# A change to a kernel

A Trainium2 kernel in Tile for eight cores. Each change is traced through the code before it is run; then its result is given, and at the end why.

## The inputs

From the reference program:

~~~python
kernel_name = 'mk_metaformer_d1_conv_nchw512_r2_ff7dfa'
~~~

The reference program's inputs, by name, type and shape, before any split over the cores:

~~~text
x: bfloat16 [4, 256, 32, 32]
L0_conv_gn_gamma: bfloat16 [256]
L0_conv_gn_beta: bfloat16 [256]
L0_conv_qkv_w: bfloat16 [768, 256, 16]
L0_conv_qkv_b: bfloat16 [768]
L0_conv_proj_w: bfloat16 [256, 256, 5]
L0_conv_proj_b: bfloat16 [256]
~~~

## The kernel

This version passes the check below. Parts that the changes do not touch are left out, as marked.

~~~python
from contextlib import ExitStack
from itertools import chain
import concourse.bass as bass
import concourse.tile as tile
from concourse import mybir
from concourse.libnrt import PhysicalAddress, logical_to_physical_core_id, get_dma_mask_from_physical
BF = mybir.dt.bfloat16
F32 = mybir.dt.float32
I32 = mybir.dt.int32
ALU = mybir.AluOpType
ACTF = mybir.ActivationFunctionType
AX = mybir.AxisListType
POOL = mybir.EngineType.Pool
PEE = mybir.EngineType.PE
ACTE = mybir.EngineType.Activation
DVEE = mybir.EngineType.DVE
SAFE = 262144.0
L = 260
NV = 258
def input_shard_spec():
    return {
        "x": ("core_a", None, None, None),
        "L0_conv_qkv_w": (("core_b", "hbm"), None, None),
        "L0_conv_qkv_b": (("core_b", "hbm"),),
    }
def _phys(arm, rank):
    base = arm.logical - arm.logical % 8
    return logical_to_physical_core_id(base + rank, arm.node_id_4, trn_type="TRN2")
def _pick(mask, taken, n):
    got = [e for e in range(16) if (mask >> e) & 1 and not (taken >> e) & 1][:n]
    assert len(got) == n
    return sum(1 << e for e in got)
def kernel(tc, ins, outs):
# ... lines 34 to 42 left out
    V, S, P, T, Y = nc.vector, nc.scalar, nc.gpsimd, nc.tensor, nc.sync
# ... lines 44 to 50 left out
    ):
        S.preload_act_table_set("natural_log_exp_and_others")
        x_sb = []
        for b in range(2):
            xt = cp.tile([128, 2, 1024], BF, name=f"x{b}")
            x_sb.append(xt)
        def load_x(b):
            for ct in range(2):
                Y.dma_start(out=x_sb[b][:, ct, :], in_=xf[b, ct * 128:(ct + 1) * 128, :])
        load_x(0)
        wn = wp.tile([128, 256, 16], BF, name="wn")
        for ch in range(2):
            Y.dma_start(out=wn[:, ch * 128:(ch + 1) * 128, :], in_=qkv_w[0:128, ch * 128:(ch + 1) * 128, :])
        gb = cp.tile([128, 2, 2], BF, name="gb")
        Y.dma_start(out=gb[:, 0, :], in_=gam[:].rearrange("(t p) -> p t", p=128))
        Y.dma_start(out=gb[:, 1, :], in_=bet[:].rearrange("(t p) -> p t", p=128))
        wvn = wp.tile([128, 128, 16], BF, name="wvn")
# ... lines 68 to 70 left out
        qb16 = cp.tile([128, 2], BF, name="qb16")
# ... lines 72 to 74 left out
        pn = wp.tile([128, 2, 256, 5], BF, name="pn")
        for ot in range(2):
            Y.dma_start(out=pn[:, ot], in_=pw_d[ot * 128:(ot + 1) * 128, :, :])
        pb16 = cp.tile([1, 256], BF, name="pb16")
# ... lines 79 to 81 left out
        xq = cp.tile([128, 2, 2, 2, 128], BF, name="xq")
# ... lines 83 to 86 left out
        ones = cp.tile([128, 1], BF, name="ones")
        P.memset(ones[:], 1.0)
        gind = cp.tile([128, 16], BF, name="gind")
# ... lines 90 to 94 left out
        eps_t = cp.tile([128, 2], F32, name="eps_t")
        P.memset(eps_t[:, 0:1], 1e-5)
        P.memset(eps_t[:, 1:2], 1e-6)
        ident = cp.tile([128, 128], BF, name="ident")
# ... lines 99 to 101 left out
        eights = cp.tile([128, 32], BF, name="eights")
        P.memset(eights[:], 8.0)
        co_t = []
        for b in range(2):
            c = cp.tile([128, 8, 6], BF, name=f"co{b}")
            P.memset(c[:, :, 4], 0.0)
            co_t.append(c)
        exp_g = cp.tile([32, 256], F32, name="exp_g")
# ... lines 110 to 114 left out
        Z, QK, KZ, VT, HB = [], [], [], [], []
        for b in range(2):
            z = cp.tile([128, 4, 2, L], BF, name=f"z{b}")
# ... lines 118 to 120 left out
        gbf = cp.tile([128, 2, 2], F32, name="gbf")
        qbf = cp.tile([128, 2], F32, name="qbf")
        iab = cp.tile([128, 2, 64], BF, name="iab")
        code = cp.tile([128, 3, 16], F32, name="code")
        mask = cp.tile([128, 3], I32, name="mask")
        code2 = cp.tile([128, 2, 24], I32, name="code2")
        pb8 = cp.tile([1, 256], BF, name="pb8")
        lsel = cp.tile([128, 128], BF, name="lsel")
        for b in range(2):
            qk = cp.tile([128, 1024], BF, name=f"qk{b}")
            kz = cp.tile([128, 1024], BF, name=f"kz{b}")
            QK.append(qk)
            KZ.append(kz)
            vt = cp.tile([128, 8, 65], BF, name=f"vt{b}")
            VT.append(vt)
            HB.append([cp.tile([64, 516], BF, name=f"hb{b}{hf}") for hf in range(2)])
        hx = [[sp.tile([128, 2, 132], BF, name=f"hx{b}{hf}") for hf in range(2)] for b in range(2)]
        gath = sp.tile([128, 2, 2, 2, 8, 128], BF, name="gath")
        glate = sp.tile([24, 8, 128], BF, name="glate")
# ... lines 140 to 151 left out
        ci = cp.tile([128, 5, 16], I32, name="ci")
# ... lines 153 to 165 left out
        def clear():
            P.tensor_copy(out=qbf[:], in_=qb16[:])
            P.tensor_scalar(out=pb8[:], in0=pb16[:], scalar1=0.125, scalar2=None, op0=ALU.mult)
            P.memset(lsel[:], 0.0)
            P.memset(gath[:].rearrange("p b c t r f -> p (b c t r f)").bitcast(I32), 0)
            P.memset(glate[:].rearrange("p r f -> p (r f)").bitcast(I32), 0)
        wqk = wp.tile([128, 2, 9, 4, 128], BF, name="wqk")
        wv = wp.tile([128, 2, 9, 2, 128], BF, name="wv")
        pT = wp.tile([128, 2, 5, 256], BF, name="pT")
        def wq_tr(ct, b1):
            ps = pp.tile([128, 8, 128], BF, name="wtr", tag="cv", bufs=4)
            for b0 in range(2):
                for j in range(4):
                    k = 4 * j + 2 * b1 + b0
                    T.transpose(ps[:, b0 * 4 + j, :], wn[:, ct * 128:(ct + 1) * 128, k], ident[:])
            return ps
        def wq_ev(ct, b1, ps, eng):
            dst = wqk[:, ct, 6 * b1:6 * b1 + 3:2].rearrange("p i j o -> p i (j o)")
            sv = ps[:].rearrange("p (i j) o -> p i (j o)", i=2)
            if eng is S:
                S.copy(out=dst, in_=sv)
            else:
                V.tensor_copy(out=dst, in_=sv)
        def wq_comb(ct):
            w = wqk[:, ct].rearrange("p i j o -> p i (j o)")
            V.tensor_tensor(out=w[:, 1:8:6], in0=w[:, 0:7:6], in1=w[:, 2:9:6], op=ALU.add)
            V.tensor_tensor(out=w[:, 4], in0=w[:, 1], in1=w[:, 7], op=ALU.add)
        def wq_comb_p(ct, o, a, c, E=P):
            w = wqk[:, ct].rearrange("p i j o -> p i (j o)")
            E.tensor_tensor(out=w[:, o], in0=w[:, a], in1=w[:, c], op=ALU.add)
        def weights_v():
            for b1 in range(2):
                ps = pp.tile([128, 8, 128], BF, name="wvt", tag="s", bufs=2)
                for b0 in range(2):
                    for sl in range(4):
                        j = (sl // 2) + 2 * (sl % 2)
                        k = 4 * j + 2 * b1 + b0
                        T.transpose(ps[:, b0 * 4 + sl, :], wvn[:, :, k], ident[:])
                for b0 in range(2):
                    i = 6 * b1 + 2 * b0
                    dst = wv[:, :, i].rearrange("p t j (h o) -> p t (j h) o", h=2)
                    sv = ps[:, b0 * 4:b0 * 4 + 4].rearrange("p s (t o) -> p t s o", t=2)
                    S.copy(out=dst, in_=sv)
                yield
            for ct in range(2):
                w = wv[:, ct].rearrange("p i j o -> p i (j o)")
                V.tensor_tensor(out=w[:, 1:8:6], in0=w[:, 0:7:6], in1=w[:, 2:9:6], op=ALU.add)
                V.tensor_tensor(out=w[:, 3:6], in0=w[:, 0:3], in1=w[:, 6:9], op=ALU.add)
        def weights_p():
            for ct in range(2):
                for k0 in (0, 4):
                    ks = list(range(k0, min(k0 + 4, 5)))
                    ps = pp.tile([128, 8, 128], BF, name="wpt", tag="s", bufs=2)
                    for i, k in enumerate(ks):
                        for ot in range(2):
                            T.transpose(ps[:, i * 2 + ot, :], pn[:, ot, ct * 128:(ct + 1) * 128, k], ident[:])
                    n = len(ks)
                    S.copy(out=pT[:, ct, k0:k0 + n, :].rearrange("p k o -> p (k o)"),
                           in_=ps[:, 0:2 * n].rearrange("p a o -> p (a o)"))
                    yield
        class Norm:
            def __init__(self, b):
                self.b, self.xs, self.z = b, x_sb[b], Z[b]
                self.co = co_t[b]
                self.xsq = kp.tile([128, 2, 1024], BF, name="xsq", tag="xsq", bufs=2)
                self.me = kp.tile([128, 8], F32, name="me", tag="me")
                self.var = kp.tile([128, 8], F32, name="var", tag="var")
                self.r = kp.tile([128, 8], F32, name="r", tag="r")
                self.nmr = kp.tile([128, 8], F32, name="nmr", tag="nmr")
                self.gs = kp.tile([128, 8, 4, 16], BF, name="gs", tag="gs")
                self.gm = kp.tile([32, 2], F32, name="gm", tag="gm")
                self.gv = kp.tile([32, 1], F32, name="gv", tag="gv")
                self.ad = kp.tile([128, 2, 2], F32, name="ad", tag="ad")
            def sq(self, ct, E):
                i, o = self.xs[:, ct], self.xsq[:, ct]
                if E is S:
                    S.activation(out=o, in_=i, func=ACTF.Square)
                else:
                    E.tensor_tensor(out=o, in0=i, in1=i, op=ALU.mult)
            def pss_mm(self, q):
                if q == 0:
                    self.pss = pp.tile([128, 2, 8], F32, name="pss", tag="av", bufs=1)
                sr = (self.xs, self.xsq)[q]
                for j in range(8):
                    for ct in range(2):
                        T.matmul(self.pss[:, q, j:j + 1], lhsT=sr[:, ct, j * 128:(j + 1) * 128], rhs=ones[:],
                                 start=ct == 0, stop=ct == 1)
            def pst_mm(self, q):
                if q == 0:
                    self.pst = pp.tile([128, 8, 4, 16], F32, name="pst", tag="ptr", bufs=1)
                sr = (self.xs, self.xsq)[q]
                for j in range(8):
                    for ct in range(2):
                        T.matmul(self.pst[:, j, 2 * q + ct, :], lhsT=sr[:, ct, j * 128:(j + 1) * 128], rhs=gind[:],
                                 start=True, stop=True)
            def sums(self):
                sm = kp.tile([128, 2, 8], F32, name="sm", tag="sm", bufs=1)
                V.tensor_reduce(out=sm[:].rearrange("p q j -> p j q"),
                                in_=self.pst[:].rearrange("p j (q t) g -> p j q (t g)", q=2), axis=AX.X, op=ALU.add)
                self.pss = sm
            def stat(self):
                me, var = self.me, self.var
                V.tensor_scalar(out=me[:], in0=self.pss[:, 0], scalar1=1.0 / 256, scalar2=None, op0=ALU.mult)
                V.tensor_tensor(out=var[:], in0=me[:], in1=me[:], op=ALU.mult)
                ex = kp.tile([128, 8], F32, name="ex", tag="ex")
                V.tensor_scalar(out=ex[:], in0=self.pss[:, 1], scalar1=1.0 / 256, scalar2=1e-6, op0=ALU.mult,
                                op1=ALU.add)
                V.tensor_tensor(out=var[:], in0=ex[:], in1=var[:], op=ALU.subtract)
                S.activation(out=self.r[:], in_=var[:], func=ACTF.Ln)
                S.activation(out=self.r[:], in_=self.r[:], func=ACTF.Exp, scale=-0.5)
            def gs_ev(self):
                S.copy(out=self.gs[:], in_=self.pst[:])
            def co_a(self):
                V.tensor_copy(out=self.co[:, :, 0], in_=self.r[:])
                V.scalar_tensor_tensor(out=self.co[:, :, 2], in0=self.me[:], scalar=-1.0, in1=self.r[:],
                                       op0=ALU.mult, op1=ALU.mult)
            def co_b(self):
                co, r, nmr = self.co, self.r, self.nmr
                V.scalar_tensor_tensor(out=nmr[:], in0=self.me[:], scalar=-1.0, in1=r[:], op0=ALU.mult, op1=ALU.mult)
                V.tensor_tensor(out=co[:, :, 5], in0=r[:], in1=r[:], op=ALU.mult)
                V.tensor_tensor(out=co[:, :, 3], in0=nmr[:], in1=nmr[:], op=ALU.mult)
                V.scalar_tensor_tensor(out=co[:, :, 1], in0=nmr[:], scalar=2.0, in1=r[:], op0=ALU.mult, op1=ALU.mult)
            def prb_mm(self, hf, q):
                if hf == 0 and q == 0:
                    self.rb = kp.tile([128, 2, 1024], BF, name="rb", tag="rb", bufs=1)
                    self.u = kp.tile([128, 2, 1024], BF, name="u", tag="u", bufs=1)
                cv = hf == 1 and self.b == 0
                prb = pp.tile([128, 512], F32, name="prb", tag="cv" if cv else "s", bufs=4 if cv else 2)
                for jj in range(4):
                    j = hf * 4 + jj
                    T.matmul(prb[:, jj * 128:(jj + 1) * 128],
                             lhsT=self.co[:, j, 2 * q:2 * q + 1].to_broadcast([128, 128]),
                             rhs=ident[:], start=True, stop=True)
                return prb
            def rb_ev(self, hf, q, prb, E):
                o = self.rb[:, q, hf * 512:(hf + 1) * 512]
                if E is S:
                    S.copy(out=o, in_=prb[:])
                else:
                    V.tensor_copy(out=o, in_=prb[:])
            def pg_mm(self):
                self.pg = pp.tile([32, 2], F32, name="pg", tag="av", bufs=1)
                n = 0
                for j in range(8):
                    for lhsT, c in ((self.gs[:, j, 0:2, :].rearrange("p t g -> p (t g)"), 0), (eights[:], 2),
                                    (self.gs[:, j, 2:4, :].rearrange("p t g -> p (t g)"), 4)):
                        T.matmul(self.pg[:], lhsT=lhsT, rhs=self.co[:, j, c:c + 2], start=n == 0, stop=n == 23)
                        n += 1
            def uh(self, hf, q):
                sl = slice(hf * 512, hf * 512 + 512)
                V.tensor_tensor(out=self.u[:, :, sl], in0=(self.u if q else self.xs)[:, :, sl],
                                in1=self.rb[:, q, sl].unsqueeze(1).to_broadcast([128, 2, 512]),
                                op=ALU.add if q else ALU.mult)
            def gm_a(self):
                V.tensor_scalar(out=self.gm[:, 0:1], in0=self.pg[:, 0:1], scalar1=1.0 / 8192, scalar2=None, op0=ALU.mult)
                V.tensor_scalar(out=self.gm[:, 1:2], in0=self.pg[:, 1:2], scalar1=1.0 / 8192, scalar2=1e-5, op0=ALU.mult,
                                op1=ALU.add)
            def gm_b(self):
                V.tensor_tensor(out=self.gv[:], in0=self.gm[:, 0:1], in1=self.gm[:, 0:1], op=ALU.mult)
            def gm_c(self):
                V.tensor_tensor(out=self.gv[:], in0=self.gm[:, 1:2], in1=self.gv[:], op=ALU.subtract)
                S.activation(out=self.gv[:], in_=self.gv[:], func=ACTF.Ln)
                S.activation(out=self.gm[:, 1:2], in_=self.gv[:], func=ACTF.Exp, scale=-0.5)
            def pe_mm(self):
                self.pe = pp.tile([128, 2, 2], F32, name="pe", tag="av", bufs=1)
                for ct in range(2):
                    T.matmul(self.pe[:, ct, :], lhsT=exp_g[:, ct * 128:(ct + 1) * 128], rhs=self.gm[:],
                             start=True, stop=True)
            def ad_op(self):
                ad, pe = self.ad, self.pe
                V.tensor_tensor(out=ad[:, 0], in0=pe[:, :, 1], in1=gbf[:, 0], op=ALU.mult)
                V.tensor_tensor(out=ad[:, 1], in0=pe[:, :, 0], in1=ad[:, 0], op=ALU.mult)
                V.tensor_tensor(out=ad[:, 1], in0=gbf[:, 1], in1=ad[:, 1], op=ALU.subtract)
            def zz(self, ct, E, a, n):
                uv = self.u[:, ct].rearrange("p (n f) -> p f n", f=4)
                sc, bi = self.ad[:, 0, ct:ct + 1], self.ad[:, 1, ct:ct + 1]
                if E is S:
                    S.activation(out=self.z[:, a:a + n, ct, 2:258], in_=uv[:, 1 + a:1 + a + n], func=ACTF.Identity,
                                 scale=sc, bias=bi)
                elif a == 3:
                    E.tensor_scalar(out=self.z[:, 3, ct, 1:257], in0=uv[:, 0], scalar1=sc, scalar2=bi,
                                    op0=ALU.mult, op1=ALU.add)
                else:
                    E.tensor_scalar(out=self.z[:, a, ct, 2:258], in0=uv[:, 1 + a], scalar1=sc, scalar2=bi,
                                    op0=ALU.mult, op1=ALU.add)
        G = {}
        def pre(b):
            z = Z[b]
            g = kp.tile([128, 9, 2, L], BF, name="g", tag="g")
            f = kp.tile([128, 2, 2, L], BF, name="f", tag="f", bufs=1)
            G[b] = [g[:, i] if i != 4 else z[:, 3] for i in range(9)]
            def sub(o, a, c):
                V.tensor_tensor(out=o, in0=a, in1=c, op=ALU.subtract)
            def sh(a):
                return a[:, :, 1:L]
            def lo(a):
                return a[:, :, 0:L - 1]
            sub(g[:, 3], z[:, 2], z[:, 3])
            sub(f[:, 0], z[:, 0], z[:, 1])
            sub(g[:, 0], f[:, 0], g[:, 3])
            yield
            sub(lo(g[:, 6]), sh(f[:, 0]), lo(g[:, 3]))
            yield
            sub(g[:, 1], z[:, 1], z[:, 3])
            sub(lo(g[:, 7]), sh(z[:, 1]), lo(z[:, 3]))
            yield
            sub(lo(g[:, 5]), sh(z[:, 0]), lo(z[:, 3]))
            sub(f[:, 1], z[:, 2], z[:, 1])
            yield
            sub(lo(g[:, 2]), lo(f[:, 1]), lo(g[:, 5]))
            sub(lo(g[:, 8]), sh(f[:, 1]), lo(g[:, 5]))
            yield
        def conv_qk(b):
            O = {}
            for i0 in (0, 1, 2):
                m1 = pp.tile([128, 256], F32, name="m1", tag="cv", bufs=4)
                mA = pp.tile([128, 2, 256], F32, name="mA", tag="cv", bufs=4)
                order = ((0, mA[:, 0]), (2, mA[:, 1]), (1, m1[:]))
                if i0 != 0 or b == 1:
                    order = (order[2], order[0], order[1])
                s1 = kp.tile([128, 256], F32, name="s1", tag="s1", bufs=2)
                for n1, (i1, dst) in enumerate(order):
                    i = 3 * i1 + i0
                    n = 0
                    for ct in range(2):
                        for j in range(4):
                            T.matmul(dst, lhsT=wqk[:, ct, i, j, :], rhs=G[b][i][:, ct, j:j + 256],
                                     start=n == 0, stop=n == 7)
                            n += 1
                    if i1 == 1:
                        if i0 == 1:
                            S.activation(out=s1[:], in_=m1[:], func=ACTF.Identity, bias=qbf[:, 0:1])
                        else:
                            S.copy(out=s1[:], in_=m1[:])
                    if n1 != 2:
                        yield
                o = kp.tile([128, 2, 256], F32, name=f"o{i0}", tag=f"o{i0}", bufs=1)
                V.tensor_tensor(out=o[:], in0=mA[:], in1=s1[:].unsqueeze(1).to_broadcast([128, 2, 256]), op=ALU.add)
                O[i0] = o
                if i0 != 0:
                    a0 = i0 - 1
                    for half, dstt, E in ((0, QK[b], V), (1, KZ[b], V)):
                        ps = slice(half * 64, half * 64 + 64)
                        dv = dstt[0:64, :].rearrange("p (n a c) -> p c a n", a=2, c=2)[:, a0]
                        E.tensor_tensor(out=dv, in0=O[2 * a0][ps], in1=O[1][ps], op=ALU.add)
                yield
        VAB = {}
        def conv_v(b):
            vab = kp.tile([128, 1032], BF, name="vab", tag="vab")
            VAB[b] = vab
            O = {}
            for i0 in (1, 0, 2):
                mt = {}
                for i1 in (1, 0, 2):
                    i = 3 * i1 + i0
                    mt[i1] = pp.tile([128, NV], F32, name=f"mv{i1}", tag="cv", bufs=4)
                    n = 0
                    for ct in range(2):
                        for j in range(2):
                            T.matmul(mt[i1][:], lhsT=wv[:, ct, i, j, :], rhs=G[b][i][:, ct, j:j + NV],
                                     start=n == 0, stop=n == 3)
                            n += 1
                    if i1 == 1:
                        s1 = kp.tile([128, NV], F32, name="s1v", tag="s1", bufs=2)
                        o = kp.tile([128, 2, NV], F32, name=f"ov{i0}", tag=f"o{i0}", bufs=1)
                        O[i0] = o
                        if i0 == 1:
                            S.activation(out=s1[:], in_=mt[1][:], func=ACTF.Identity, bias=qbf[:, 1:2])
                        else:
                            S.copy(out=s1[:], in_=mt[1][:])
                    else:
                        V.tensor_tensor(out=o[:, i1 // 2], in0=mt[i1][:], in1=s1[:], op=ALU.add)
                    if i1 != 2:
                        yield
                if i0 != 1:
                    a0 = 0 if i0 == 0 else 1
                    dv = vab[:].rearrange("p (n a c) -> p c a n", a=2, c=2)[:, a0]
                    V.tensor_tensor(out=dv, in0=o[:], in1=O[1][:], op=ALU.add)
                yield
        SQ = {}
        def squares(b, a0):
            if a0 == 0:
                sq = kp.tile([128, 2, 1024], BF, name="sq", tag=("u", "rb")[b], bufs=1)
                SQ[b] = sq
            for q, a in ((0, QK[b]), (1, KZ[b])):
                o = SQ[b][:, q].rearrange("p (n a c) -> p c a n", a=2, c=2)[:, a0]
                i = a[:].rearrange("p (n a c) -> p c a n", a=2, c=2)[:, a0]
                if a0 == 0:
                    P.tensor_tensor(out=o, in0=i, in1=i, op=ALU.mult)
                else:
                    S.activation(out=o, in_=i, func=ACTF.Square)
        mxn = cp.tile([128, 2, 2], BF, name="mxn")
        flag = cp.tile([1, 1], I32, name="flag")
        def bound1(b):
            pn2 = pp.tile([128, 2, 8], F32, name="pn2", tag="av", bufs=1)
            for q in range(2):
                for j in range(8):
                    T.matmul(pn2[:, q, j:j + 1], lhsT=SQ[b][:, q, j * 128:(j + 1) * 128], rhs=ones[:],
                             start=True, stop=True)
            V.tensor_reduce(out=mxn[:, b], in_=pn2[:], axis=AX.X, op=ALU.max)
        def bound2():
            pr = pp.tile([1, 4, 128], F32, name="pr", tag="av", bufs=1)
            for i in range(4):
                T.matmul(pr[:, i, :], lhsT=mxn[:, i // 2, i % 2:i % 2 + 1], rhs=ident[:], start=True, stop=True)
            m4 = kp.tile([1, 2, 2], F32, name="m4", tag="m4")
            V.tensor_reduce(out=m4[:].rearrange("p a b -> p (a b)"), in_=pr[:], axis=AX.X, op=ALU.max)
            m2 = kp.tile([1, 2], F32, name="m2", tag="m2")
            V.tensor_tensor(out=m2[:], in0=m4[:, :, 0], in1=m4[:, :, 1], op=ALU.mult)
            m1 = kp.tile([1, 1], F32, name="mm", tag="mm")
            V.tensor_tensor(out=m1[:], in0=m2[:, 0:1], in1=m2[:, 1:2], op=ALU.max)
            V.tensor_scalar(out=flag[:], in0=m1[:], scalar1=SAFE, scalar2=None, op0=ALU.is_gt)
        def true_max():
            f = nc.values_load(flag[0:1, 0:1], engines=[PEE, DVEE], min_val=0, max_val=1,
                               skip_runtime_bounds_check_because="a comparison writes 0 or 1")
            with tc.If(f > 0):
                for b in range(2):
                    mh = kp.tile([128, 8, 2], F32, name="mh", tag="mh", bufs=1)
                    for t in range(8):
                        for h in range(2):
                            ps = pp.tile([128, 512], F32, name="fs", tag="s", bufs=2)
                            T.matmul(ps[:], lhsT=QK[b][:, t * 128:(t + 1) * 128], rhs=KZ[b][:, h * 512:(h + 1) * 512],
                                     start=True, stop=True)
                            V.tensor_reduce(out=mh[:, t, h:h + 1], in_=ps[:], axis=AX.X, op=ALU.max)
                    mb = kp.tile([128, 8], BF, name="mb", tag="mb", bufs=1)
                    V.tensor_reduce(out=mb[:], in_=mh[:], axis=AX.X, op=ALU.max)
                    for h in range(2):
                        pm = pp.tile([128, 512], F32, name="pm", tag="s", bufs=2)
                        for t in range(4):
                            V.tensor_copy(out=lsel[:, 64:65], in_=mb[:, h * 4 + t:h * 4 + t + 1])
                            T.matmul(pm[:, t * 128:(t + 1) * 128], lhsT=lsel[:], rhs=ident[:], start=True, stop=True)
                        V.tensor_scalar(out=QK[b][64:65, h * 512:(h + 1) * 512], in0=pm[64:65, :], scalar1=-1.0,
                                        scalar2=None, op0=ALU.mult)
        def vtrans(b):
            pv = pp.tile([128, 8, 64], F32, name="pv", tag="ptr", bufs=1)
            for s in range(8):
                T.matmul(pv[:, s, :], lhsT=VAB[b][:, s * 128:s * 128 + 128], rhs=iab[:, 0], start=True, stop=False)
                T.matmul(pv[:, s, :], lhsT=VAB[b][:, s * 128 + 8:s * 128 + 136], rhs=iab[:, 1], start=False, stop=True)
            V.tensor_copy(out=VT[b][:, :, 0:64], in_=pv[:])
        PT = {}
        def scores(b, hf):
            pt = kp.tile([128, 8, 512], BF, name="pt", tag="pt", bufs=3)
            PT[b, hf] = pt
            for s in range(8):
                late = (b == 1 or hf == 1 and s > 4) and s % 2 == 1
                ps = pp.tile([128, 512], F32, name="sc", tag="cv" if late else "s", bufs=4 if late else 2)
                T.matmul(ps[:], lhsT=KZ[b][:, s * 128:(s + 1) * 128], rhs=QK[b][:, hf * 512:(hf + 1) * 512],
                         start=True, stop=True)
                S.activation(out=pt[:, s, :], in_=ps[:], func=ACTF.Exp, scale=0.125)
                yield
        def attend(b, hf):
            pt = PT[b, hf]
            pa = pp.tile([128, 4, 65], F32, name="pa", tag="av", bufs=1)
            for t in range(4):
# ... lines 519 to 521 left out
                if t < 3:
                    yield
            rec = kp.tile([128, 4], F32, name="rec", tag="rec")
            V.reciprocal(out=rec[:], in_=pa[:, :, 64])
            ht = kp.tile([128, 4, 64], BF, name="ht", tag="ht")
            V.tensor_tensor(out=ht[:], in0=pa[:, :, 0:64], in1=rec[:].unsqueeze(2).to_broadcast([128, 4, 64]),
                            op=ALU.mult)
            yield
            ph = pp.tile([64, 512], BF, name="ph", tag="ptr", bufs=1)
            for t in range(4):
                T.transpose(ph[:, t * 128:(t + 1) * 128], ht[:, t, :], ident[:])
            V.tensor_copy(out=HB[b][hf][:, 2:514], in_=ph[:])
            if hf == 0:
                V.tensor_copy(out=HB[b][1][:, 0:2], in_=ph[:, 510:512])
            yield
        def extra(b):
            pe2 = pp.tile([128, 8, 2], F32, name="pe2", tag="ptr", bufs=1)
            for s in range(8):
                T.matmul(pe2[:, s, :], lhsT=KZ[b][:, s * 128:(s + 1) * 128], rhs=QK[b][:, 512:514], start=True, stop=True)
            pt2 = kp.tile([128, 8, 2], BF, name="pt2", tag="pt2", bufs=1)
            S.activation(out=pt2[:], in_=pe2[:], func=ACTF.Exp, scale=0.125)
            yield
            pa2 = pp.tile([2, 65], F32, name="pa2", tag="ptr", bufs=1)
            for s in range(8):
                T.matmul(pa2[:], lhsT=pt2[:, s, :], rhs=VT[b][:, s, :], start=s == 0, stop=s == 7)
            rec2 = kp.tile([2, 1], F32, name="rec2", tag="rec2", bufs=1)
            V.reciprocal(out=rec2[:], in_=pa2[:, 64:65])
            ht2 = kp.tile([2, 64], BF, name="ht2", tag="ht2", bufs=1)
            V.tensor_scalar(out=ht2[:], in0=pa2[:, 0:64], scalar1=rec2[:], scalar2=None, op0=ALU.mult)
            yield
            ph2 = pp.tile([64, 2], BF, name="ph2", tag="ptr", bufs=1)
            T.transpose(ph2[:], ht2[:], ident[0:2, 0:2])
            V.tensor_copy(out=HB[b][0][:, 514:516], in_=ph2[:])
            yield
        RES = {}
        def resid(b):
            res = kp.tile([128, 2, 256], F32, name="res", tag="res", bufs=1)
            rr = kp.tile([128, 2, 4], F32, name="rr", tag="rr")
            pxp = pp.tile([128, 2, 256], BF, name="pxp", tag=("ptr", "av")[b], bufs=1)
            px = kp.tile([128, 2, 256], BF, name="px", tag="px")
            for tt in range(2):
                for ct in range(2):
                    T.transpose(pxp[:, tt, ct * 128:(ct + 1) * 128], xq[:, ct, b, tt, :], ident[:])
            V.tensor_copy(out=px[:], in_=pxp[:])
            yield
            for tt in range(2):
                bs = kp.tile([128, 6], F32, name="bs", tag="bs")
                V.bn_stats(out=bs[:], in_=px[:, tt])
                V.bn_aggr(out=rr[:, tt, 0:2], in_=bs[:])
            S.activation(out=rr[:, :, 2], in_=rr[:, :, 1], func=ACTF.Ln, bias=eps_t[:, 1:2])
            S.activation(out=rr[:, :, 2], in_=rr[:, :, 2], func=ACTF.Exp, scale=-0.5)
            yield
            V.scalar_tensor_tensor(out=rr[:, :, 3], in0=rr[:, :, 0], scalar=-1.0, in1=rr[:, :, 2],
                                   op0=ALU.mult, op1=ALU.mult)
            V.tensor_scalar(out=rr[:, :, 2], in0=rr[:, :, 2], scalar1=1.0, scalar2=None, op0=ALU.add)
            for tt in range(2):
                V.tensor_scalar(out=res[:, tt], in0=px[:, tt], scalar1=rr[:, tt, 2:3], scalar2=rr[:, tt, 3:4],
                                op0=ALU.mult, op1=ALU.add)
            yield
            hl = kp.tile([128, 2, 2, 256], BF, name="hl", tag="hl")
            RES[b] = hl
            V.tensor_copy(out=hl[:, 0], in_=res[:])
            V.tensor_tensor(out=hl[:, 1], in0=res[:], in1=hl[:, 0], op=ALU.subtract)
            yield
        PO = {}
        GRP = [(0, (0,)), (0, (1,)), (1, (0,)), (1, (1,))]
        def proj(g):
            b, hfs = GRP[g]
            po = pp.tile([128, len(hfs), 256], F32, name="po", tag="cv", bufs=4)
            PO[g] = po
            for tt, hf in enumerate(hfs):
                T.matmul(po[:, tt, :], lhsT=eights[0:1, 0:1].to_broadcast([1, 128]), rhs=pb8[0:1, :], start=tt == 0,
                         stop=False, skip_group_check=True)
                for i in range(2):
                    T.matmul(po[:, tt, :], lhsT=ident[:], rhs=RES[b][:, i, hf, :], start=False, stop=False,
                             skip_group_check=True)
            yield
            for tt, hf in enumerate(hfs):
                n = 0
                for ct in range(2):
                    for k in range(5):
                        T.matmul(po[:, tt, :], lhsT=hx[b][hf][:, ct, k:k + 128], rhs=pT[:, ct, k, :],
                                 start=False, stop=n == 9, skip_group_check=True)
                        n += 1
                    yield
        OG = {}
        def ffn(g):
# ... lines 609 to 611 left out
            def tl(shape, dt, name):
                return kp.tile(shape, dt, name=name, tag=name, bufs=2)
# ... lines 614 to 617 left out
            V.bn_aggr(out=mv[:], in_=bs[:])
            S.activation(out=rr[:], in_=mv[:, 1:2], func=ACTF.Ln, bias=eps_t[:, 0:1])
            S.activation(out=rr[:], in_=rr[:], func=ACTF.Exp, scale=-0.5)
            nr = tl([128, 2], F32, "nr")
            nn = tl([128, 64], F32, "nn")
# ... lines 623 to 625 left out
            V.tensor_scalar(out=nr[:, 0:1], in0=rr[:], scalar1=1.0, scalar2=None, op0=ALU.add)
            yield
            hp = tl([128, 4], F32, "hp")
            fl = tl([128, 2], I32, "fl")
# ... lines 630 to 642 left out
            o16 = tl([128, 256], BF, "o16")
            S.activation(out=o16[:], in_=t[:, 0], func=ACTF.Identity, scale=nr[:, 0:1], bias=nr[:, 1:2])
            rg = tl([128, 24], BF if split else F32, "rgs" if split else "rg")
            S.activation(out=rg[:], in_=t[:, 0, 64:88], func=ACTF.Identity, scale=nr[:, 0:1], bias=nr[:, 1:2])
            sh = tl([128, 3], I32, "sh")
            V.tensor_tensor(out=sh[:, 0:1], in0=ix[:, 0:1], in1=ix[:, 1:2], op=ALU.bitwise_or)
# ... lines 649 to 657 left out
            if split:
                dg = tl([128, 128], BF, "dg")
                S.activation(out=dg[:], in_=ident[:], func=ACTF.Copy, scale=act[:, 0:1])
            else:
                e = tl([128, 24], BF, "e")
                V.tensor_tensor(out=e[:], in0=eq[:, 0], in1=eq[:, 1], op=ALU.add)
                V.scalar_tensor_tensor(out=o16[:, 64:88], in0=e[:], scalar=act[:, 0:1], in1=rg[:], op0=ALU.mult,
                                       op1=ALU.add)
            yield
            og = tl([128, 2, 1, 128], BF, "og")
            ol = tl([24, 1, 128], BF, "ol") if split else None
            OG[g] = og, ol
            pf = pp.tile([128, 2, 128], BF, name="pf", tag="ptr", bufs=1)
            for ct in range(2):
                T.transpose(pf[:, ct], o16[:, ct * 128:(ct + 1) * 128], ident[:])
            S.copy(out=og[:, :, 0], in_=pf[:])
            yield
            if not split:
                return
            pl = pp.tile([24, 128], F32, name="pl", tag="av", bufs=1)
# ... lines 678 to 680 left out
            V.tensor_copy(out=ol[:, 0], in_=pl[:])
            yield
        if True:
            def send_h(g):
# ... lines 685 to 702 left out
            def send_o(g, late):
# ... lines 704 to 706 left out
                for arm in tc.SwitchCoreId([POOL]):
# ... lines 708 to 712 left out
                        parts = [(og[:, tt], glate[:, r, :]) for tt, hf in enumerate(hfs)]
                    else:
                        parts = [(og[:, ct, tt], gath[:, b, ct, hf, r, :]) for ct in range(2) for tt, hf in enumerate(hfs)]
                    tr, taken = [], 0
                    for sr, dst in parts:
                        mm = _pick(m, taken, bin(m).count("1") // len(parts))
                        taken |= mm
                        tr.append(bass.RemoteDMATransfer(
                            dma_engine_mask=mm, src=sr,
                            dst=bass.Dst(dst, rid=pa.rid, pnc=pa.pnc, write_sem=sem.sem)))
                    cc.remote_dma_fused(tr)
                    if r == 0:
                        tot = sum(bin(get_dma_mask_from_physical(_phys(arm, s), pd)).count("1") for s in range(8))
                        cc.wait_inc(sem, tot, acquire=[glate[:]] if late else [gath[:, b, :, hf] for hf in hfs])
            def store(g, c0, c1, eng):
                b, hfs = GRP[g]
                for hf in hfs:
                    ov = out.rearrange("(a b) c h w -> b c a (h w)", a=2)[b, c0:c1, :, hf * 512:hf * 512 + 512]
                    if (c0, c1) == (64, 88):
                        sv = glate[:]
                    else:
                        sv = gath[c0 % 128:(c1 - 1) % 128 + 1, b, c0 // 128, hf]
                    eng.dma_start(out=ov, in_=sv.rearrange("p (a q) f -> p a (q f)", a=2))
            def run(g):
                for _ in g:
                    pass
            def step(g, n=1):
                for _ in range(n):
                    next(g, None)
            def warm(n):
                w = pp.tile([128, 512], F32, name="warm", tag="cv", bufs=4)
                for i in range(n):
                    T.matmul(w[:], lhsT=ident[:], rhs=x_sb[0][:, 0, 0:512], start=True, stop=True)
            A, B = Norm(0), Norm(1)
            p0, p1 = pre(0), pre(1)
            with tc.manual_schedule(engines={PEE, DVEE, ACTE, POOL}):
                A.sq(0, V)
                A.sq(1, V)
                A.pss_mm(0)
                A.pss_mm(1)
                A.pst_mm(0)
                A.pst_mm(1)
                A.stat()
                A.gs_ev()
                A.co_a()
                b00 = A.prb_mm(0, 0)
                b01 = A.prb_mm(0, 1)
                b10 = A.prb_mm(1, 0)
                b11 = A.prb_mm(1, 1)
                A.co_b()
                A.rb_ev(0, 0, b00, S)
                A.rb_ev(0, 1, b01, S)
                A.rb_ev(1, 0, b10, S)
                A.rb_ev(1, 1, b11, S)
                A.pg_mm()
                A.uh(0, 0)
                A.uh(0, 1)
                A.gm_a()
                A.uh(1, 0)
                A.gm_b()
                A.gm_c()
                w00 = wq_tr(0, 0)
                wq_ev(0, 0, w00, S)
                A.pe_mm()
                w10 = wq_tr(1, 0)
                A.uh(1, 1)
                A.ad_op()
                for ct in range(2):
                    A.zz(ct, S, 0, 2)
                    A.zz(ct, P, 2, 1)
                    A.zz(ct, V, 3, 1)
                w01 = wq_tr(0, 1)
                w11 = wq_tr(1, 1)
                wq_ev(1, 0, w10, V)
                wq_ev(0, 1, w01, S)
                wq_ev(1, 1, w11, S)
                B.sq(0, P)
                step(p0)
                warm(3)
                wq_comb_p(0, 3, 0, 6)
                wq_comb_p(1, 3, 0, 6)
                step(p0)
                B.sq(1, S)
                clear()
                wq_comb(0)
                wq_comb(1)
                run(p0)
                wq_comb_p(0, 5, 2, 8, V)
                wq_comb_p(1, 5, 2, 8, V)
            with tc.manual_schedule(engines={PEE}), ExitStack() as stack:
                wvg = weights_v()
                c0, c1 = conv_qk(0), conv_qk(1)
                step(c0, 3)
                B.pst_mm(0)
                B.pst_mm(1)
                B.sums()
                B.gs_ev()
                B.stat()
                B.co_a()
                step(c0)
                bb = [B.prb_mm(0, 0), B.prb_mm(0, 1)]
                B.rb_ev(0, 0, bb[0], S)
                B.rb_ev(0, 1, bb[1], S)
                B.co_b()
                step(c0)
                bb = [B.prb_mm(1, 0), B.prb_mm(1, 1)]
                B.rb_ev(1, 0, bb[0], S)
                B.rb_ev(1, 1, bb[1], S)
                B.uh(0, 0)
                B.uh(0, 1)
                B.pg_mm()
                B.gm_a()
                B.gm_b()
                B.gm_c()
                B.uh(1, 0)
                B.uh(1, 1)
                cc = stack.enter_context(tc.collective(replica_groups=[list(range(8))], sems=9,
                                                       shared_outs=[t[:] for t in (*hx[0], *hx[1], gath, glate)]))
                step(c0)
                B.pe_mm()
                B.ad_op()
                for ct in range(2):
                    B.zz(ct, S, 0, 3)
                    B.zz(ct, V, 3, 1)
                step(p1, 3)
                run(c0)
                run(p1)
                wpg = weights_p()
                r0, r1 = resid(0), resid(1)
                squares(0, 0)
                squares(0, 1)
                step(c1)
                step(wvg)
                step(c1)
                step(wvg)
                step(c1)
                step(wvg)
                step(wpg)
                step(c1)
                step(wpg)
                step(c1)
                run(wpg)
                step(c1)
                squares(1, 0)
                step(c1, 2)
                run(c1)
                squares(1, 1)
                bound1(0)
                v0, v1 = conv_v(0), conv_v(1)
                step(v0, 5)
                bound1(1)
                step(v0)
                bound2()
                run(v0)
                step(v1, 2)
                vtrans(0)
                true_max()
                bg = chain(scores(0, 0), scores(0, 1), scores(1, 0), scores(1, 1))
                a0, a1, a2, a3 = attend(0, 0), attend(0, 1), attend(1, 0), attend(1, 1)
                ex0, ex1 = extra(0), extra(1)
                f0, f1, f2, f3 = ffn(0), ffn(1), ffn(2), ffn(3)
                q0, q1, q2, q3 = proj(0), proj(1), proj(2), proj(3)
                step(r0)
                step(r1)
                step(bg, 2)
                for i in range(7):
                    step(v1)
                    step(bg, 1 + i % 2)
                    step(r0 if i < 3 else r1)
                    if i in (2, 4, 6):
                        step(ex0)
                step(bg)
                step(a0, 2)
                step(bg)
                step(a0, 2)
                step(bg)
                vtrans(1)
                step(bg)
                run(a0)
                send_h(0)
                step(bg)
                step(a1, 2)
                step(bg)
                step(a1, 2)
                step(bg, 2)
                step(ex1)
                run(a1)
                send_h(1)
                step(bg)
                step(q0)
                step(ex1)
                step(bg, 2)
                run(ex1)
                step(q0)
                step(bg)
                step(a2)
                run(q0)
                step(bg)
                step(a2)
                step(q1)
                step(bg)
                step(a2)
                step(q1)
                step(bg)
                step(a2)
                run(q1)
                step(bg)
                run(a2)
                send_h(2)
                run(bg)
                step(f0, 2)
                step(q2)
                step(a3, 2)
                run(f0)
                send_o(0, 0)
                store(0, 128, 256, Y)
                store(0, 0, 128, Y)
                step(a3, 2)
                step(f1, 2)
                run(a3)
                send_h(3)
                step(q2)
                run(f1)
                send_o(1, 0)
                store(1, 128, 256, Y)
                store(1, 0, 128, Y)
                run(q2)
                step(q3)
                step(f2, 2)
                step(q3)
                run(f2)
                send_o(2, 0)
                store(2, 128, 256, Y)
                store(2, 0, 128, Y)
                run(q3)
                step(f3, 3)
                send_o(3, 0)
                store(3, 128, 256, Y)
                store(3, 0, 64, S)
                store(3, 88, 128, Y)
                run(f3)
                send_o(3, 1)
                store(3, 64, 88, S)
~~~

## The check

Each version is built for the chip and then run in the instruction-level simulator with its race detector on. The run must end, and the outputs must be finite and agree with the reference within bounds. A version can fail by a data race, a semaphore race, a deadlock, NaN or inf, wrong values, a read of memory that it has not written, or a refusal by the build. The simulator fills memory that was never written with NaN and refuses most reads of bytes that still belong to an earlier tile. Tile gives a tile its slot at its first write; tiles of one tag take their slots in the order in which the code first writes them, while other ready work may be reordered; a deadlock over slots is found when the kernel is built. The race detector takes semaphore waits and drains, with what follows from them, as order. Queue order serves between TensorE's matmuls and transposes, except in the row-tile case below; on another engine it does not order a compute instruction's write after an earlier compute instruction's read, whatever the distance. It also counts as data races, when nothing orders them, two engines on one PSUM bank and 32-partition quadrant, reads included; two matmuls from different row tiles of one tiling mode into one bank and quadrant; and two Pool instructions in which different Q7 cores both read or both write the same 16 partitions, the cores being counted from each operand's start partition. A wait on an engine's compute instruction covers its earlier compute instructions. Most reads of SBUF or PSUM bytes last written under another tensor's name are refused, padding included.

## Change 1, to the kernel above

~~~diff
--- before.py
+++ after.py
@@ -272,11 +272,11 @@
                                 op1=ALU.add)
                 V.tensor_tensor(out=var[:], in0=ex[:], in1=var[:], op=ALU.subtract)
                 S.activation(out=self.r[:], in_=var[:], func=ACTF.Ln)
+                S.activation(out=self.co[:, :, 0], in_=self.r[:], func=ACTF.Exp, scale=-0.5)
                 S.activation(out=self.r[:], in_=self.r[:], func=ACTF.Exp, scale=-0.5)
             def gs_ev(self):
                 S.copy(out=self.gs[:], in_=self.pst[:])
             def co_a(self):
-                V.tensor_copy(out=self.co[:, :, 0], in_=self.r[:])
                 V.scalar_tensor_tensor(out=self.co[:, :, 2], in0=self.me[:], scalar=-1.0, in1=self.r[:],
                                        op0=ALU.mult, op1=ALU.mult)
             def co_b(self):
@@ -367,6 +367,7 @@
             sub(lo(g[:, 6]), sh(f[:, 0]), lo(g[:, 3]))
             yield
             sub(g[:, 1], z[:, 1], z[:, 3])
+            yield
             sub(lo(g[:, 7]), sh(z[:, 1]), lo(z[:, 3]))
             yield
             sub(lo(g[:, 5]), sh(z[:, 0]), lo(z[:, 3]))
@@ -381,7 +382,7 @@
                 m1 = pp.tile([128, 256], F32, name="m1", tag="cv", bufs=4)
                 mA = pp.tile([128, 2, 256], F32, name="mA", tag="cv", bufs=4)
                 order = ((0, mA[:, 0]), (2, mA[:, 1]), (1, m1[:]))
-                if i0 != 0 or b == 1:
+                if b == 1 or i0 == 2:
                     order = (order[2], order[0], order[1])
                 s1 = kp.tile([128, 256], F32, name="s1", tag="s1", bufs=2)
                 for n1, (i1, dst) in enumerate(order):
@@ -768,13 +769,13 @@
                 A.uh(0, 0)
                 A.uh(0, 1)
                 A.gm_a()
-                A.uh(1, 0)
                 A.gm_b()
                 A.gm_c()
+                A.uh(1, 0)
                 w00 = wq_tr(0, 0)
                 wq_ev(0, 0, w00, S)
+                w10 = wq_tr(1, 0)
                 A.pe_mm()
-                w10 = wq_tr(1, 0)
                 A.uh(1, 1)
                 A.ad_op()
                 for ct in range(2):
@@ -788,20 +789,26 @@
                 wq_ev(1, 1, w11, S)
                 B.sq(0, P)
                 step(p0)
-                warm(3)
-                wq_comb_p(0, 3, 0, 6)
-                wq_comb_p(1, 3, 0, 6)
-                step(p0)
+                warm(2)
                 B.sq(1, S)
                 clear()
-                wq_comb(0)
-                wq_comb(1)
+                step(p0)
+                wq_comb_p(0, 1, 0, 2, V)
+                wq_comb_p(1, 1, 0, 2, V)
+                step(p0)
+                wq_comb_p(0, 3, 0, 6, V)
+                wq_comb_p(1, 3, 0, 6, V)
+                step(p0)
+                for o, a, c in ((7, 6, 8), (4, 1, 7)):
+                    wq_comb_p(0, o, a, c, V)
+                    wq_comb_p(1, o, a, c, V)
                 run(p0)
                 wq_comb_p(0, 5, 2, 8, V)
                 wq_comb_p(1, 5, 2, 8, V)
             with tc.manual_schedule(engines={PEE}), ExitStack() as stack:
                 wvg = weights_v()
                 c0, c1 = conv_qk(0), conv_qk(1)
+                v0, v1 = conv_v(0), conv_v(1)
                 step(c0, 3)
                 B.pst_mm(0)
                 B.pst_mm(1)
@@ -810,16 +817,22 @@
                 B.stat()
                 B.co_a()
                 step(c0)
+                step(wvg)
+                step(c0)
+                step(wvg)
+                step(c0)
                 bb = [B.prb_mm(0, 0), B.prb_mm(0, 1)]
                 B.rb_ev(0, 0, bb[0], S)
                 B.rb_ev(0, 1, bb[1], S)
                 B.co_b()
+                B.uh(0, 0)
+                B.uh(0, 1)
                 step(c0)
+                step(wvg)
                 bb = [B.prb_mm(1, 0), B.prb_mm(1, 1)]
                 B.rb_ev(1, 0, bb[0], S)
                 B.rb_ev(1, 1, bb[1], S)
-                B.uh(0, 0)
-                B.uh(0, 1)
+                step(c0)
                 B.pg_mm()
                 B.gm_a()
                 B.gm_b()
@@ -828,25 +841,21 @@
                 B.uh(1, 1)
                 cc = stack.enter_context(tc.collective(replica_groups=[list(range(8))], sems=9,
                                                        shared_outs=[t[:] for t in (*hx[0], *hx[1], gath, glate)]))
-                step(c0)
+                run(c0)
+                step(v0, 2)
                 B.pe_mm()
                 B.ad_op()
                 for ct in range(2):
                     B.zz(ct, S, 0, 3)
                     B.zz(ct, V, 3, 1)
-                step(p1, 3)
-                run(c0)
+                step(p1, 4)
+                run(v0)
                 run(p1)
                 wpg = weights_p()
                 r0, r1 = resid(0), resid(1)
                 squares(0, 0)
                 squares(0, 1)
-                step(c1)
-                step(wvg)
-                step(c1)
-                step(wvg)
-                step(c1)
-                step(wvg)
+                step(c1, 3)
                 step(wpg)
                 step(c1)
                 step(wpg)
@@ -858,12 +867,10 @@
                 run(c1)
                 squares(1, 1)
                 bound1(0)
-                v0, v1 = conv_v(0), conv_v(1)
-                step(v0, 5)
+                step(v1, 2)
                 bound1(1)
-                step(v0)
+                step(v1)
                 bound2()
-                run(v0)
                 step(v1, 2)
                 vtrans(0)
                 true_max()
@@ -876,7 +883,8 @@
                 step(r1)
                 step(bg, 2)
                 for i in range(7):
-                    step(v1)
+                    if i < 5:
+                        step(v1)
                     step(bg, 1 + i % 2)
                     step(r0 if i < 3 else r1)
                     if i in (2, 4, 6):
~~~

### Trace

1. The diff in order.
   - `stat`/`co_a`: `co[:, :, 0]` is now written by ScalarE as Exp(-0.5·Ln var), before `r` is overwritten in place. The VectorE copy is gone.
   - `pre`: one more `yield`, between `g[:, 1]` and `g[:, 7]`.
   - `conv_qk`: the m1-first order now holds for `b == 1 or i0 == 2`, so batch 0 with i0=1 goes mA first (tag `cv`).
   - First block: `A.uh(1, 0)` goes after `gm_c`, and `w10` before `pe_mm` (tags `cv`, `av`).
   - `warm(2)`; `B.sq(1, S)` and `clear()` move up; the `wqk` sums go to VectorE as single adds.
   - Second block: `v0, v1` are created early; `weights_v` steps run among `c0`; `B.uh(0, *)` moves earlier; `v0` runs before `c1` (tags `s`, `cv`, `s1`, `o0..o2`).
   - Later: `v1` gets steps 2, 1, 2 and then five in the loop.

2. Does `co[:, :, 0]` keep its value and its writer before `prb_mm`? After the first line `r` holds Ln(var). The new line `S.activation(out=self.co[:, :, 0], in_=self.r[:], func=ACTF.Exp, scale=-0.5)` reads that, and the next line overwrites `r` with the same Exp. Both read Ln(var) and compute the same function; the old copy rounded fp32 `r` to bf16, the new output rounds at the write. The Trainium skill gives ScalarE fp32 internals, and a bf16 SBUF output with stride 6 elements is a plain access pattern. The read of `r` before its overwrite is a WAR on one tile, and the RAW to TensorE's `lhsT=self.co[:, j, 2 * q:2 * q + 1]` is on `co`; both are dependencies recorded from the tile accesses. Column 4, set by the Pool memset, is a different column. `stat()` precedes `prb_mm` for A and for B.

3. Are all nine `wqk` planes right? `wq_ev` writes 6·b1 and 6·b1+2, so 0, 2, 6, 8. The new adds are 1=0+2, 3=0+6, 7=6+8, 4=1+7, 5=2+8. The old `wq_comb` gave `1:8:6` = {1,7} from {0,6}+{2,8}, then 4=1+7. The operands match. In the loop `((7, 6, 8), (4, 1, 7))`, plane 7 is written for both ct before plane 4 reads it, and plane 1 came earlier. All are SBUF bf16 on VectorE starting at partition 0, hence legal and in one quadrant.

4. Does any generator lose work? `pre` now has six yields. For p0: step 1 gives g3, f0, g0; step 2 g6; step 3 g1; step 4 g7; `run` gives g5, f1, g2, g8. For p1: `step(p1, 4)` then `run(p1)`, complete before `c1`.
   `conv_qk` has nine yields. c0 gets 3, then single steps 4, 5, 6, 7, 8, then `run(c0)`: complete.
   `weights_v` yields twice and then does the sums. Its three steps come after c0 steps 4, 5 and 7, so the third performs the `wv` sums, before `step(v0, 2)`.
   `conv_v` has nine yields; i0=1 occupies steps 1–3, i0=0 steps 4–6, i0=2 steps 7–9. v1 gets 2+1+2=5, then five at `if i < 5`, so ten: the tenth merely ends it. The final `vab` write falls in step 9, at loop trip i=3, ahead of `vtrans(1)`.

5. Can the first block, with four engines in fixed order, wait in a circle? `cv` first writes are b10, b11, w00, w10, w01, w11, warm, over four slots. w00 and w10 take the two unused slots. w01 needs b10 freed by `rb_ev(1, 0)` on ScalarE, w11 needs b11, and warm needs w00 freed by `wq_ev(0, 0, w00, S)`.
   ScalarE order: four `rb_ev`, the Ln and Exp of `gm_c`, `wq_ev` of w00, the `zz` activations, the w01 and w11 copies, then `B.sq(1, S)`.
   VectorE order: uh(0,0), uh(0,1), gm_a, gm_b, gm_c, uh(1,0), uh(1,1), ad_op, `zz`, the w10 copy.
   `pe_mm` needs the gm Exp, which needs VectorE's subtract, which needs `pg`; none needs anything queued behind it. `wq_ev` of w00 waits only on w00, which TensorE issues before `pe_mm`. Every edge goes backward in the written order, so no cycle exists.

6. Slots in the second block. Tag `s`, two slots, before the collective: wvt, wvt, prb(0,0), prb(0,1), prb(1,0), prb(1,1). ScalarE reads each and the written TensorE order agrees with the reads. The third `wvg` step allocates nothing in PSUM.
   Tag `cv`, trip i0=1 of c0: mA now takes its slot first because it is first written, and m1 next. mA waits for its add with s1, and s1 comes from m1, which needs a slot. Two tiles per trip over four slots leave room even with the previous trip's two outstanding. At i0=2 the slots return from trip i0=0. No trip needs a fifth.
   mA[:, 0] and mA[:, 1] share one 2 KiB bank, and start flags clear the bank's bits there; but group 0 ends at n=7 before group 1 starts, so no open sum is lost. A different tile is m1, in another bank.

7. Do the single slots `o0`, `o1`, `o2` survive `v0` moving before `c1`? Their first-write order is c0, v0, c1, v1. `run(c0)` precedes `step(v0, 2)`, `run(v0)` precedes `step(c1, 3)`, and `run(c1)` precedes the first `step(v1, 2)`. No two generators using these tags overlap, so each slot's last reader is written before its next first write. `s1` holds two and rotates likewise.

8. G and vab buffers. v0 still reads `G[0]` while p1 writes `G[1]`; previously v0 ran even after c1, so the two `g` tiles already had to coexist. The `f` tile has one slot, and p0 is finished before p1 begins. VAB[1] is first written in v1 step 6, inside the loop; `vtrans(0)` comes after step 5, so even one `vab` slot would not block.

9. `B.uh(0, 0)` and `B.uh(0, 1)` earlier: they read `rb[:, q, 0:512]`, written by `B.rb_ev(0, 0)` and `B.rb_ev(0, 1)` just above. The second half of `rb` is written afterward at other columns. `u` belongs to B after A's `zz` read its predecessor. `squares(0, 0)` takes tag `u` still after B's `zz`.

10. `av` and the branch: B's pg, pe, then pn2 twice, then `pr` each have their reader written before the next. `true_max` now finds v1 at step 5 instead of 2. The branch uses `s`, `mh`, `mb`, `QK`, `KZ` and `lsel`; v1 holds `cv`, `s1`, `o0`, `o1`. No tag is shared, so nothing inside the branch waits for v1's later steps. `scores` reaches only (0,1) s=3 by the loop's end (2+10=12 steps), below its `cv` use.

11. `clear()` earlier: its Pool writes of `qbf`, `pb8`, `lsel`, `gath` and `glate` remain before all their users and before the collective. Parts of `attend`, `ffn` and the sends are not printed; the diff leaves them alone.

12. Weighing: no fault was found. The riskiest new access is v0's read of `wv` ahead of `c1`, closed by the third `step(wvg)` before `step(v0, 2)`; next is the mA-first order, closed by four `cv` slots. The forecast is that the version passes, with the remaining risk in a slot cycle of the scheduler.

Verdict before the run: it passes the check (chance of passing: 88 in 100).

### Result

The version passed the check.

## Why change 1 passed

A near version read memory that it had not written, or went out of bounds:

~~~text
concourse.bass_interp.WorkerFailure: Worker process crashed during simulation: 1 (exit code 1), 2 (exit code 1), 3 (exit code 1), 4 (exit code 1), 5 (exit code 1), 6 (exit code 1), 7 (exit code 1), 8 (exit code 1)
Worker 1 raised RuntimeError: Attempt to read data for sbuf tensor qk1_184 (id: 38) accessed memory that's partially uninitialized
(The other workers' errors are in this exception's `raised`, and on stderr.)
~~~

From that version to this one:

~~~diff
--- before.py
+++ after.py
@@ -856,5 +856,5 @@
                 squares(0, 0)
                 squares(0, 1)
-                step(c1)
+                step(c1, 3)
                 step(wpg)
                 step(c1)
~~~

The change takes `step(wvg)` out of the `c1` sequence, and the `step(c1)` calls interleaved with it had a second job: bringing `conv_qk(1)` far enough before `squares(1, 0)`. `conv_qk` yields three times per `i0`. The write to `QK[b]` and `KZ[b]` for `a0 = 0` stands at the end of trip `i0 = 1`, so it is traced in step 6; the one for `a0 = 1` is traced in step 9.

In this version `step(c1, 3)` plus three single steps make 6 before `squares(1, 0)`, as in the kernel before the change. `run(c1)` then completes step 9 before `squares(1, 1)`.

The near version differs only in that line: `step(c1)` gives 1+1+1+1 = 4 steps, one into trip `i0 = 1`. `squares(1, 0)` then reads the `a0 = 0` columns of `QK[1]` before any printed code has written them. Its message names `qk1_184` as "partially uninitialized"; the instruction is not named, likely the Pool multiply in `squares`.

The rule comes from the code and the message: a read traced before its write does not depend on that write, so nothing delays it until that write is done. That the rest of change 1 is sound rests on this pass; its behaviour on a chip was not run.

The trace in hindsight. The forecast was right, but the tightest place was not counted. Step 4 asks "Does any generator lose work?" and counts `p0`, `p1`, `c0`, `wvg` and `v1`, yet leaves out `c1`, whose six steps before `squares(1, 0)` carry the case. Step 12 named "v0's read of `wv` ahead of `c1`" as riskiest; that closure is correct, though the near version broke elsewhere. The pass settles the doubt about a "slot cycle of the scheduler" for this build. Step 11 named left-out lines without resting on them.

To carry over. When a change regroups calls that step a generator, recount for each generator which step contains a write, and how many steps are traced before each reader of it outside the generator.
